# A change to a kernel

A Trainium2 kernel in raw Bass. Each change is traced through the code before it is run; then its result is given, and at the end why.

## The inputs

From the reference program:

~~~python
kernel_name = 'mk_gnn_ffn_d1_gnn_r32_87b2a9'
~~~

The reference program's inputs, by name, type and shape:

~~~text
x: float32 [3125, 256]
src: int32 [53125]
dst: int32 [53125]
L0_gnn_W: float32 [256, 256]
L0_gnn_att_src: float32 [4, 64]
L0_gnn_att_dst: float32 [4, 64]
L0_gnn_bias: float32 [256]
L0_ffn_W_ih: float32 [1024, 256]
L0_ffn_W_hh: float32 [1024, 256]
L0_ffn_b_ih: float32 [1024]
L0_ffn_b_hh: float32 [1024]
L0_ffn_W_lin: float32 [2, 256]
L0_ffn_b_lin: float32 [2]
L0_ffn_fw_att: float32 [1, 256]
L0_ffn_bw_att: float32 [1, 256]
~~~

## The kernel

This version passes the check below. Parts that the changes do not touch are left out, as marked.

~~~python
from contextlib import ExitStack
import numpy as np
import concourse.bass as bass
from concourse import mybir
F32 = mybir.dt.float32
F16 = mybir.dt.float16
BF16 = mybir.dt.bfloat16
I32 = mybir.dt.int32
ALU = mybir.AluOpType
ACT = mybir.ActivationFunctionType
AX = mybir.AxisListType
N = 3125
D = 256
HEADS, HD = 4, 64
EDGES = 53125
WIN = 125
NW = N // WIN
TILES = 18
UNIT = TILES * 128
HR = HD + 1
MSG = HEADS * HR
# ... lines 22 to 28 stand in the diff
SLOT_GATE = [0, 1, 2, 3, 6, 7, 4, 5]
TOL = 2.0 ** -20
EPS = 1e-5
SLOPE = 0.2
def build(nc, x, src, dst, gnn_w, att_src, att_dst, gnn_bias, w_ih, w_hh, b_ih, b_hh,
          w_lin, b_lin, fw_att, bw_att, out):
    ctx = ExitStack()
    def sb(name, shape, dt=F32):
        return ctx.enter_context(nc.sbuf_tensor(name, shape, dt))
# ... lines 38 to 41 left out
    with ctx:
        table = nc.dram_tensor("node_table", [N, ROW], F32).ap()
        dst_f = nc.dram_tensor("dst_f", [EDGES + UNIT], F32).ap()
        src_f = nc.dram_tensor("src_f", [EDGES + UNIT], F32).ap()
        x1 = sb("x1", [WIN, NW, D])
        hT = sb("hT", [128, 2 * (KS + 1) * CH])
        arena = sb("arena", [128, 8 * N])
        acc = sb("acc", [WIN, NW, ROW])
# ... lines 50 to 56 left out
        ad_l = sb("ad_l", [WIN, NW, HEADS])
        mx_l = sb("mx_l", [WIN, NW, HEADS])
        units_i = sb("units_i", [1, 2, SLOTS], I32)
        pairs_i = sb("pairs_i", [1, 1], I32)
        cell = sb("cell", [128, 2, CH])
        start_c = sb("start_c", [128, 2, CH])
        h_rows = hT[:, :].rearrange("p (a k c) -> p a k c", a=2, k=KS + 1)
        xproj = arena[:, :].rearrange("p (s k c) -> p s k c", s=8, k=KS)
        at = 0
        def carve(rows, size):
# ... lines 67 to 77 stand in the diff
        with ExitStack() as c1:
            def sb1(name, shape, dt=F32):
                return c1.enter_context(nc.sbuf_tensor(name, shape, dt))
            def sem1(name):
                return c1.enter_context(nc.semaphore(name))
            gw = sb1("gw", [128, 2, D])
            att = sb1("att", [WIN, 2, D])
            edge_i = sb1("edge_i", [WIN, 2, EDGES // WIN], I32)
            at = 2 * 8 * D
            edge_f = carve(WIN, 2 * (EDGES // WIN)).rearrange("p (a e) -> p a e", a=2)
            pad = sb1("pad", [128, 2, TILES])
            below = carve(WIN, EDGES // WIN)
# ... lines 90 to 105 left out
            uid = sb1("uid", [1, SLOTS])
# ... lines 107 to 112 left out
            x_in, w_in, e_in, att_in, lw_in, sm_in = map(sem1, ("x_in", "w_in", "e_in", "att_in", "lw_in", "sm_in"))
            pool_step, const_done, e_float, scratch = map(sem1, ("pool_step", "const_done", "e_float", "scratch"))
            dve_step, var_ready, sd_ready = map(sem1, ("dve_step", "var_ready", "sd_ready"))
            yn_ready, ynt_psum, ynt_ready, h_psum = map(sem1, ("yn_ready", "ynt_psum", "ynt_ready", "h_psum"))
            h_copied, logit_done, cnt_ready, fst_psum = map(sem1, ("h_copied", "logit_done", "cnt_ready", "fst_psum"))
            wt_psum, wt_copied, smt_psum, tab_out = map(sem1, ("wt_psum", "wt_copied", "smt_psum", "tab_out"))
# ... lines 119 to 127 left out
            def _(sp):
                sp.dma_start(edge_i[:, 0, :], dst.rearrange("(p e) -> p e", p=WIN)).then_inc(e_in, 16)
                sp.dma_start(edge_i[:, 1, :], src.rearrange("(p e) -> p e", p=WIN)).then_inc(e_in, 16)
                sp.dma_start(x1[:, :, :], x.rearrange("(w p) f -> p w f", p=WIN)).then_inc(x_in, 16)
                sp.wait_ge(e_float, 2)
                sp.dma_start(dst_f[0:EDGES].rearrange("(p e) -> p e", p=WIN), edge_f[:, 0, :]).then_inc(scratch, 16)
                sp.dma_start(src_f[0:EDGES].rearrange("(p e) -> p e", p=WIN), edge_f[:, 1, :]).then_inc(scratch, 16)
                sp.wait_ge(const_done, 1)
                sp.dma_start(dst_f[EDGES:EDGES + UNIT].rearrange("(p e) -> p e", p=128), pad[:, 0, :]).then_inc(scratch, 16)
                sp.dma_start(src_f[EDGES:EDGES + UNIT].rearrange("(p e) -> p e", p=128), pad[:, 1, :]).then_inc(scratch, 16)
                rows = table.rearrange("(w p) r -> p w r", p=WIN)
                for b in range(5):
                    sp.wait_ge(h_copied, 5 * b + 5)
                    sp.wait_ge(logit_done, 5 * b + 5)
                    sp.dma_start(rows[:, 5 * b:5 * b + 5, :], acc[:, 5 * b:5 * b + 5, :]).then_inc(tab_out, 16)
                sp.wait_ge(scratch, 64)
                sp.wait_ge(tab_out, 80)
            @block.gpsimd
            def _(pool):
                pool.memset(ident[:, :], 0.0).then_inc(pool_step, 1)
                pool.wait_ge(pool_step, 1)
                pool.affine_select(out=ident[:, :], in_=ident[:, :], compare_op=ALU.not_equal, fill=1.0, base=0,
                                   pattern=[[-1, 128]], channel_multiplier=1).then_inc(pool_step, 1)
# ... lines 151 to 153 left out
                pool.memset(acc[:, :, 0:MSG].rearrange("p w (h r) -> p w h r", h=HEADS)[:, :, :, HD:HR], 1.0).then_inc(pool_step, 1)
# ... lines 155 to 161 left out
                pool.memset(counts[:, NW:NW + 1], float(EDGES // WIN)).then_inc(pool_step, 1)
# ... lines 163 to 166 left out
            def _(act):
# ... lines 168 to 190 left out
            def _(dve):
                n = 0
                def chain(ins):
                    nonlocal n
                    n += 1
                    ins.then_inc(dve_step, 1)
                    dve.wait_ge(dve_step, n)
# ... lines 198 to 209 left out
                dve.tensor_scalar(tmp[:, 0, :], meanvar[:, :, 1], EPS, None, ALU.add).then_inc(var_ready, 1)
# ... lines 211 to 223 left out
                def normalise(w):
                    if w >= 5:
                        dve.wait_ge(ynt_psum, w - 4)
                    dve.tensor_scalar(yn[:, w % 5, :], x1[:, w, :], meanvar[:, w, 0:1], rstd[:, w:w + 1],
                                      ALU.subtract, ALU.mult).then_inc(yn_ready, 1)
                for w in range(3):
                    normalise(w)
                for w in range(NW):
# ... lines 232 to 237 left out
                    for j in range(2):
                        dve.tensor_tensor(prod[:, j, :].rearrange("p (h r) -> p h r", h=HEADS), h_w,
                                          att[:, j, :].rearrange("p (h r) -> p h r", h=HEADS), ALU.mult).then_inc(dve_step, 1)
# ... lines 241 to 244 left out
                    dve.tensor_reduce(acc[:, w, MSG:ROW], prod[:, 0, :].rearrange("p (h r) -> p h r", h=HEADS),
                                      AX.X, ALU.add).then_inc(logit_done, 1)
# ... lines 247 to 254 left out
                for s, m in enumerate(SLOT_GATE):
                    dve.tensor_tensor(biasT[:, s:s + 1], smallT[:, m:m + 1], smallT[:, 8 + m:9 + m], ALU.add).then_inc(dve_step, 1)
# ... lines 257 to 264 left out
                chain(dve.tensor_tensor_scan(uend[:, 0:NW], nblk[:, :], zer[:, :], 0.0, ALU.add, ALU.add))
                chain(dve.tensor_copy(ubeg[:, 1:NW + 1], uend[:, 0:NW]))
                chain(dve.tensor_tensor(cmp[:, :, 0:NW], uend[:, 0:NW].unsqueeze(1).to_broadcast([1, SLOTS, NW]),
                                        uid[:, :].unsqueeze(2).to_broadcast([1, SLOTS, NW]), ALU.is_le))
                chain(dve.tensor_reduce(uwin[:, :], cmp[:, :, 0:NW], AX.X, ALU.add))
                chain(dve.scalar_tensor_tensor(out=adj[:, :], in0=ubeg[:, :], scalar=-float(UNIT), in1=fst[:, :],
                                               op0=ALU.mult, op1=ALU.add))
                chain(dve.tensor_tensor(cmp[:, :, :], uwin[:, :].unsqueeze(2).to_broadcast([1, SLOTS, NW + 1]),
                                        wid[:, :].unsqueeze(1).to_broadcast([1, SLOTS, NW + 1]), ALU.is_equal))
                chain(dve.tensor_tensor(cmp[:, :, :], cmp[:, :, :], adj[:, :].unsqueeze(1).to_broadcast([1, SLOTS, NW + 1]), ALU.mult))
                chain(dve.tensor_reduce(uoff[:, :], cmp[:, :, :], AX.X, ALU.add))
                chain(dve.scalar_tensor_tensor(out=uoff[:, :], in0=uid[:, :], scalar=float(UNIT), in1=uoff[:, :],
                                               op0=ALU.mult, op1=ALU.add))
                chain(dve.tensor_scalar(uoff[:, :], uoff[:, :], float(EDGES), None, ALU.min))
# ... lines 279 to 285 stand in the diff
            @block.tensor
            def _(pe):
                pe.wait_ge(const_done, 1)
                pe.wait_ge(w_in, 16)
                def project(w):
                    pe.wait_ge(ynt_ready, w + 1)
                    if w >= 2:
                        pe.wait_ge(h_copied, w - 1)
                    for a in range(2):
                        last = pe.matmul(h_p[w % 2], ynT[:, w % 5, a, :], gw[:, a, :], start=(a == 0), stop=(a == 1))
                    last.then_inc(h_psum, 1)
                for w in range(NW):
# ... lines 298 to 300 left out
                    for a in range(2):
                        last = pe.transpose(yT_p[w % 2][:, a, :], yn[:, w % 5, 128 * a:128 * a + 128], ident[0:WIN, 0:WIN])
                    last.then_inc(ynt_psum, 1)
# ... lines 304 to 311 left out
                for g in range(8):
# ... lines 313 to 315 left out
                    for j in range(4):
                        m = 4 * half + j
                        last = pe.transpose(wT_p[g % 2][:, 128 * j:128 * j + 128],
                                            stage_w[g // 4][:, m, 128 * a:128 * a + 128], ident[:, :])
                    last.then_inc(wt_psum, 1)
        with ExitStack() as c2:
            def sb2(name, shape, dt=F32):
                return c2.enter_context(nc.sbuf_tensor(name, shape, dt))
            def sem2(name):
                return c2.enter_context(nc.semaphore(name))
            H18 = HEADS * TILES
            raw = [sb2(f"raw{q}", [2 * TILES, 128]) for q in range(2)]
            dst_x = [sb2(f"dst_x{q}", [H18, 128]) for q in range(2)]
# ... lines 329 to 335 stand in the diff
            vend = sb2("vend", [H18, 128])
            vrest = sb2("vrest", [128, HEADS, TILES])
            vT = sb2("vT", [128, TILES, 3 * HEADS + 1], BF16)
            absent = sb2("absent", [WIN, TILES])
            cand = sb2("cand", [WIN, HEADS, TILES])
            bmax = sb2("bmax", [WIN, HEADS])
# ... lines 342 to 348 stand in the diff
            shrink = sb2("shrink", [WIN, HEADS])
# ... lines 350 to 399 stand in the diff
                    sp.dma_start(raw[q][TILES:2 * TILES, :], src_f[bass.ds(off, UNIT)].rearrange("(i p) -> i p", p=128)).then_inc(edges_in[q], 16)
# ... lines 401 to 550 stand in the diff
                    chain(dve.tensor_tensor(zt[:, :], bmax[:, :], ad_w, ALU.add))
                    chain(dve.scalar_tensor_tensor(out=zt[:, :], in0=zt[:, :], scalar=SLOPE, in1=zt[:, :],
# ... lines 553 to 589 stand in the diff
            def sem3(name):
                return c3.enter_context(nc.semaphore(name))
            WB = 5
            gbias = sb3("gbias", [WIN, D])
            rden = sb3("rden", [WIN, NW, HEADS])
            stats3 = sb3("stats3", [WIN, WB, 6])
            mv3 = sb3("mv3", [WIN, WB, 2])
            var3 = sb3("var3", [WIN, WB])
# ... lines 598 to 603 left out
            (bias_in, rden_ready, x1_step, var3_ready, sd3_ready, y3_ready, y3T_psum, y3T_ready,
             proj_psum, proj_done, inv_ready, waited3) = map(sem3, ("bias_in", "rden_ready", "x1_step", "var3_ready",
# ... lines 606 to 612 left out
            def _(sp):
                sp.dma_start(gbias[:, :], gnn_bias.partition_broadcast(WIN)).then_inc(bias_in, 16)
            @block.scalar
            def _(act):
                with act.Fori(0, NW // WB) as b:
                    act.wait_ge(var3_ready, b + 1)
                    act.activation(sd3[:, :], var3[:, :], ACT.Sqrt).then_inc(sd3_ready, 1)
                    for i in range(WB):
                        act.wait_ge(y3T_psum, WB * b + i + 1)
                        act.activation(y3T[:, i, :, :], y3T_p[i % 2], ACT.Copy).then_inc(y3T_ready, 1)
            @block.vector
            def _(dve):
# ... lines 625 to 629 left out
                def body(b):
# ... lines 631 to 637 left out
                    def chain(ins):
                        nonlocal n
                        n += 1
                        ins.then_inc(x1_step, 1)
                        dve.wait_ge(x1_step, STEPS * b + n)
                    def win(t, i, size):
# ... lines 644 to 650 left out
                    dve.sem_inc(waited3, 1)
                    each(lambda i: dve.bn_stats(stats3[:, i, :], win(x1, i, D)))
                    dve.sem_inc(waited3, 1)
                    each(lambda i: dve.bn_aggr(mv3[:, i, :], stats3[:, i, :]))
                    dve.tensor_scalar(var3[:, :], mv3[:, :, 1], EPS, None, ALU.add).then_inc(var3_ready, 1)
# ... lines 656 to 661 left out
                    dve.tensor_tensor(inv3[:, :], inv3[:, :], t3[:, :], ALU.mult).then_inc(inv_ready, 1)
                    dve.wait_ge(inv_ready, b + 1)
                    for i in range(WB):
                        dve.tensor_scalar(y3[:, i, :], win(x1, i, D), mv3[:, i, 0:1], inv3[:, i:i + 1],
                                          ALU.subtract, ALU.mult).then_inc(y3_ready, 1)
                def evacuate(b):
                    for i in range(WB):
                        dve.wait_ge(proj_psum, WB * b + i + 1)
                        for j in range(2):
                            dst_v = xproj[:, 4 * j:4 * j + 4, :, bass.ds(5 * (WB * b + i), 5)].rearrange("p s k c -> p s c k")
                            for s in range(4):
                                dve.tensor_scalar(dst_v[:, s, :, :], proj_p[i % 2][j][:, s, :].rearrange("p (c k) -> p c k", c=5),
                                                  biasT[:, 4 * j + s:4 * j + s + 1], None, ALU.add).then_inc(proj_done, 1)
# ... lines 675 to 680 left out
            def _(pe):
                def project(b, i):
# ... lines 683 to 685 left out
                    for j in range(2):
                        for s in range(4):
                            m = SLOT_GATE[4 * j + s]
                            for a in range(2):
                                last = pe.matmul(proj_p[i % 2][j][:, s, :], wihT[:, a, 128 * m:128 * m + 128],
                                                 y3T[:, i, a, :], start=(a == 0), stop=(a == 1))
                    last.then_inc(proj_psum, 1)
                with pe.Fori(0, NW // WB) as b:
                    for i in range(WB):
# ... lines 695 to 697 left out
                        for a in range(2):
                            last = pe.transpose(y3T_p[i % 2][:, a, :], y3[:, i, 128 * a:128 * a + 128], ident[0:WIN, 0:WIN])
# ... lines 700 to 703 left out
        with ExitStack() as c4:
# ... lines 705 to 724 left out
            def phases(eng, step, reset, check):
# ... lines 726 to 738 left out
                with eng.If(flag > 0):
                    with eng.Fori(0, CH - 1) as r:
                        base = r * KS + (WARM + KS)
# ... lines 742 to 751 left out
            def _(sp):
                sp.wait_ge(again_ready, 1)
            @block.tensor
            def _(pe):
                pe.wait_ge(zeroed, 3)
                def step(n, row_in, row_out, k, lo, shift):
                    for q in range(2):
                        a, b = span(q, lo)
                        pe.wait_ge(h_ready[q], n + 1)
                        for s, m in enumerate(SLOT_GATE):
                            for kk in range(2):
                                last = pe.matmul(gates_p[q][:, s, 0:b - a], whhT[:, kk, 128 * m:128 * m + 128],
                                                 h_rows[:, kk, bass.ds(row_in, 1), a:b].rearrange("p k c -> p (k c)"),
                                                 start=(kk == 0), stop=(kk == 1))
                        last.then_inc(gates_psum[q], 1)
# ... lines 767 to 771 left out
            def _(act):
                def step(n, row_in, row_out, k, lo, shift):
                    for q in range(2):
                        a, b = span(q, lo)
                        g = gates[q][:, :, 0:b - a]
                        act.wait_ge(gates_sum[q], n + 1)
                        act.activation(g[:, 0:6, :], g[:, 0:6, :], ACT.Sigmoid).then_inc(sig_done[q], 1)
                        act.activation(g[:, 6:8, :], g[:, 6:8, :], ACT.Tanh).then_inc(tanh_done[q], 1)
                    for q in range(2):
                        a, b = span(q, lo)
                        act.wait_ge(cell_ready[q], n + 1)
                        act.activation(th[q][:, :, 0:b - a], cell[:, :, a:b], ACT.Tanh).then_inc(th_ready[q], 1)
                phases(act, step, None, None)
            @block.vector
            def _(dve):
# ... lines 787 to 794 left out
                def step(n, row_in, row_out, k, lo, shift):
                    for q in range(2):
                        a, b = span(q, lo)
                        g = gates[q][:, :, 0:b - a]
                        dve.wait_ge(gates_psum[q], n + 1)
                        dve.wait_ge(h_ready[q], n + 1)
                        dve.tensor_tensor(g, gates_p[q][:, :, 0:b - a],
                                          xproj[:, :, bass.ds(k, 1), a - shift:b - shift].rearrange("p s k c -> p s (k c)"),
                                          ALU.add).then_inc(gates_sum[q], 1)
                    for q in range(2):
                        a, b = span(q, lo)
                        g = gates[q][:, :, 0:b - a]
                        dve.wait_ge(sig_done[q], n + 1)
                        dve.tensor_tensor(fc[q][:, :, 0:b - a], g[:, 2:4, :], cell[:, :, a:b], ALU.mult).then_inc(cell_parts[q], 1)
                        dve.wait_ge(tanh_done[q], n + 1)
                        dve.tensor_tensor(ig[q][:, :, 0:b - a], g[:, 0:2, :], g[:, 6:8, :], ALU.mult).then_inc(cell_parts[q], 1)
                        dve.wait_ge(cell_parts[q], 2 * n + 2)
                        dve.tensor_tensor(cell[:, :, a:b], fc[q][:, :, 0:b - a], ig[q][:, :, 0:b - a], ALU.add).then_inc(cell_ready[q], 1)
                    for q in range(2):
                        a, b = span(q, lo)
                        g = gates[q][:, :, 0:b - a]
                        dve.wait_ge(th_ready[q], n + 1)
                        dve.tensor_tensor(hrow(row_out, a, b), g[:, 4:6, :], th[q][:, :, 0:b - a], ALU.mult).then_inc(h_ready[q], 1)
# ... lines 818 to 850 left out
        with ExitStack() as c5:
# ... lines 852 to 877 left out
            def _(sp):
                sp.dma_start(blin[:, :], b_lin.partition_broadcast(128)).then_inc(blin_in, 16)
                rows = out.rearrange("(w p) f -> p w f", p=WIN)
# ... lines 881 to 885 left out
            def _(pool):
                pool.memset(zeros, 0.0).then_inc(zero_ready, 1)
            @block.tensor
            def _(pe):
                pe.wait_ge(wdiff_ready, 2)
                for i, (k0, k1) in enumerate(blocks):
                    if i >= 4:
                        pe.wait_ge(mask_done, 2 * (i - 3))
                    for a in range(2):
                        last = pe.matmul(logit_p[i % 4][:, 0:(k1 - k0) * CH], wdiff[:, a, :],
# ... lines 896 to 899 left out
                for w in range(NW):
                    if w >= 4:
                        pe.wait_ge(x_done, w - 3)
                    for a in range(2):
                        last = pe.transpose(resT_p[w % 4][:, 128 * a:128 * a + 128], res[:, a, WIN * w:WIN * w + WIN], ident[:, :])
                    last.then_inc(resT_psum, 1)
            @block.scalar
            def _(act):
# ... lines 908 to 912 left out
            def _(dve):
                n = 0
                def chain(ins):
                    nonlocal n
                    n += 1
                    ins.then_inc(out_step, 1)
                    dve.wait_ge(out_step, n)
# ... lines 920 to 966 left out
~~~

## The check

Each version is built for the chip and then run in the instruction-level simulator with its race detector on. The run must end, and the outputs must be finite and agree with the reference within bounds. A version can fail by a data race, a semaphore race, a deadlock, NaN or inf, wrong values, a read of memory that it has not written, or a refusal by the build. The simulator fills memory that was never written with NaN and refuses most reads of bytes that still belong to an earlier tile.

## Change 1, to the kernel above

~~~diff
--- before.py
+++ after.py
@@ -22,7 +22,8 @@
 ROW = MSG + HEADS
 BIG = 1.0e30
 EXTRA = EDGES // UNIT
-SLOTS = NW + EXTRA + 4
+SPAN = 6
+SLOTS = NW + EXTRA + 8
 CH, KS = 125, 25
 WARM = 36
 HALF = [(0, 63), (63, CH)]
@@ -67,11 +68,11 @@
             nonlocal at
             at += size
             return arena[0:rows, at - size:at]
-        gath = [carve(128, TILES * ROW).rearrange("p (i r) -> p i r", i=TILES) for _ in range(2)]
-        onehot = [carve(128, TILES * WIN).rearrange("p (i n) -> p i n", i=TILES) for _ in range(2)]
-        onehot_h = [carve(128, TILES * WIN // 2).bitcast(BF16).rearrange("p (i n) -> p i n", i=TILES) for _ in range(2)]
-        onehotT = [carve(WIN, UNIT // 2).bitcast(BF16).rearrange("p (i e) -> p i e", i=TILES) for _ in range(2)]
-        node_id = hT[:, 0:N]
+        gath = [carve(128, TILES * ROW).rearrange("p (i r) -> p i r", i=TILES) for _ in range(3)]
+        onehot = [carve(128, TILES * 128).rearrange("p (i n) -> p i n", i=TILES) for _ in range(2)]
+        onehot_h = [carve(128, TILES * 128 // 2).bitcast(BF16).rearrange("p (i n) -> p i n", i=TILES) for _ in range(2)]
+        onehotT = [carve(128, UNIT // 2).bitcast(BF16).rearrange("p (i e) -> p i e", i=TILES) for _ in range(2)]
+        node_id = hT[:, 0:N + 3]
         stage_w = [arena[:, i * 8 * D:(i + 1) * 8 * D]
                    .rearrange("p (m d) -> p m d", m=8) for i in range(2)]
         bank = [ps(f"bank{i}") for i in range(8)]
@@ -279,7 +280,7 @@
                 chain(dve.tensor_copy(units_i[:, 1, :], uoff[:, :]))
                 chain(dve.tensor_scalar(uwin[:, :], uwin[:, :], float(NW - 1), None, ALU.min))
                 chain(dve.tensor_copy(units_i[:, 0, :], uwin[:, :]))
-                chain(dve.tensor_scalar(uid[:, :], uid[:, :], 2.0, 1.0, ALU.mult, ALU.add))
+                chain(dve.tensor_scalar(uid[:, :], uid[:, :], float(SPAN), 1.0, ALU.mult, ALU.add))
                 chain(dve.tensor_tensor(uwin[:, :], uend[:, NW - 1:NW].to_broadcast([1, SLOTS]), uid[:, :], ALU.is_gt))
                 chain(dve.tensor_reduce(pairs[:, :], uwin[:, :], AX.X, ALU.add))
                 dve.tensor_copy(pairs_i[:, :], pairs[:, :]).then_inc(units_done, 1)
@@ -329,7 +330,7 @@
             ends = [sb2(f"ends{q}", [H18, 129]) for q in range(2)]
             cut = [sb2(f"cut{q}", [H18, 128]) for q in range(2)]
             dst_p = [sb2(f"dst_p{q}", [128, TILES]) for q in range(2)]
-            src_p = [sb2(f"src_p{q}", [128, TILES], I32) for q in range(2)]
+            src_p = [sb2(f"src_p{t}", [128, TILES], I32) for t in range(3)]
             ident_h = sb2("ident_h", [128, 128], BF16)
             slog = sb2("slog", [128, HEADS, TILES])
             vmax = sb2("vmax", [H18, 128])
@@ -342,7 +343,7 @@
             zt = sb2("zt", [WIN, HEADS])
             mnew = sb2("mnew", [WIN, HEADS])
             mrest = sb2("mrest", [WIN, HEADS])
-            tab = sb2("tab", [WIN, 6 * HEADS], BF16)
+            tab = sb2("tab", [128, 6 * HEADS], BF16)
             ad_parts = sb2("ad_parts", [WIN, NW, 3 * HEADS], BF16)
             ad_rest = sb2("ad_rest", [WIN, NW, HEADS])
             dm = sb2("dm", [WIN, HEADS])
@@ -350,50 +351,54 @@
             by_edge = sb2("by_edge", [128, 2, TILES, HEADS])
             ez = sb2("ez", [128, TILES, HEADS])
             el = sb2("el", [128, TILES, HEADS])
-            prob = sb2("prob", [128, TILES, HEADS])
+            prob = [sb2(f"prob{q}", [128, TILES, HEADS]) for q in range(2)]
             edges_in = [sem2("edges_in0"), sem2("edges_in1")]
-            gathered = [sem2("gathered0"), sem2("gathered1")]
+            gathered = [sem2(f"gathered{t}") for t in range(3)]
             (prep_done, pidx_ready, idx_ready, oh_ready, oht_psum, oht_ready, slog_ready, slogT_ready, vend_ready,
              vT_psum, vT_ready, nmax_psum, tab_ready, dm_ready, shrink_ready, edge_psum, el_ready, prob_ready,
              msg_ready, agg_done, acc_done, set_once, ids_ready, dst_ready, ends_ready, gat_step, waited,
-             ident_ready, ohf_ready, adp_ready, cand_ready, mnew_ready, mx_kept, acc_shrunk, edge_step) = map(sem2, (
+             ident_ready, ohf_ready, adp_ready, cand_ready, mnew_ready, mx_kept, acc_shrunk, edge_step,
+             vmax_ready, split_step) = map(sem2, (
                  "prep_done", "pidx_ready", "idx_ready", "oh_ready", "oht_psum", "oht_ready", "slog_ready",
                  "slogT_ready", "vend_ready", "vT_psum", "vT_ready", "nmax_psum", "tab_ready", "dm_ready",
                  "shrink_ready", "edge_psum", "el_ready", "prob_ready", "msg_ready", "agg_done", "acc_done",
                  "set_once", "ids_ready", "dst_ready", "ends_ready", "gat_step", "waited", "ident_ready",
-                 "ohf_ready", "adp_ready", "cand_ready", "mnew_ready", "mx_kept", "acc_shrunk", "edge_step"))
+                 "ohf_ready", "adp_ready", "cand_ready", "mnew_ready", "mx_kept", "acc_shrunk", "edge_step",
+                 "vmax_ready", "split_step"))
             block = c2.enter_context(nc.Block())
             pidx_p = bank[0][:, 0:2 * TILES]
             slogT_p = bank[1][0:H18, 0:128]
             vT_p = bank[2][:, 0:H18].rearrange("p (h i) -> p h i", h=HEADS)
-            nmax_p = bank[3][0:WIN, 0:TILES * (3 * HEADS + 1)].rearrange("p (i h) -> p i h", i=TILES)
+            nmax_p = bank[3][:, 0:TILES * (3 * HEADS + 1)].rearrange("p (i h) -> p i h", i=TILES)
             edge_p = bank[4][:, 0:TILES * 6 * HEADS].rearrange("p (i h) -> p i h", i=TILES)
-            agg_p = bank[5][0:WIN, 0:MSG]
+            agg_p = bank[5][:, 0:MSG]
             def g_bank(u, q, g):
                 return (q + g) % 2
             GT = 6
             GROUPS = TILES // GT
-            oht_p = [bank[6 + b][0:WIN, :].bitcast(BF16)[:, 0:GT * 128] for b in range(2)]
+            oht_p = [bank[6 + b][:, :].bitcast(BF16)[:, 0:GT * 128] for b in range(2)]
             def after(eng, signal, count):
                 if not (isinstance(count, int) and count <= 0):
                     eng.wait_ge(signal, count)
-            def schedule(eng, index, spread, compute):
-                index(0, 0, 0)
-                index(1, 1, 0)
-                spread(0, 0, 0)
-                spread(1, 1, 0)
-                compute(0, 0, 0)
-                n_pairs = eng.value_load(pairs_i[0:1, 0:1], min_val=NW // 2, max_val=(NW + EXTRA) // 2)
-                with eng.Fori(0, n_pairs) as k:
-                    spread(2 * k + 2, 0, k + 1)
-                    compute(2 * k + 1, 1, k)
-                    spread(2 * k + 3, 1, k + 1)
-                    compute(2 * k + 2, 0, k + 1)
-            def nothing(u, q, turn):
+            def schedule(eng, index, spread, front, step, back):
+                for u in range(3):
+                    index(u, u)
+                for u in range(2):
+                    spread(u, u)
+                front(0, 0)
+                groups = eng.value_load(pairs_i[0:1, 0:1], min_val=(NW - 1) // SPAN, max_val=(NW + EXTRA) // SPAN)
+                with eng.Fori(0, groups) as k:
+                    for m in range(SPAN):
+                        step(SPAN * k + m, m, k)
+                back(eng.snap(groups * SPAN), 0)
+            def nothing(u, m):
                 pass
+            def turns(k, m, n):
+                return k * (SPAN // n) + (m // n + 1)
             @block.sync
             def _(sp):
-                def load(u, q, turn):
+                def load(u, m):
+                    q = m % 2
                     after(sp, prep_done, u - 1)
                     off = sp.value_load(units_i[0:1, 1, bass.ds(u, 1)], min_val=0, max_val=EDGES)
                     sp.dma_start(raw[q][0:TILES, :], dst_f[bass.ds(off, UNIT)].rearrange("(i p) -> i p", p=128)).then_inc(edges_in[q], 16)
@@ -401,150 +406,188 @@
                     for h in range(HEADS):
                         sp.dma_start(dst_x[q][TILES * h:TILES * h + TILES, :],
                                      dst_f[bass.ds(off, UNIT)].rearrange("(i p) -> i p", p=128)).then_inc(edges_in[q], 16)
-                load(0, 0, 0)
-                load(1, 1, 0)
-                schedule(sp, nothing, nothing, lambda u, q, turn: load(u + 2, q, turn + 1))
+                schedule(sp, load, nothing, nothing, lambda i, m, k: load(i + 3, m + 3), nothing)
             @block.gpsimd
             def _(pool):
-                pool.iota(node_id, pattern=[[1, N]], base=0, channel_multiplier=0,
+                pool.iota(node_id, pattern=[[1, N + 3]], base=0, channel_multiplier=0,
                           allow_small_or_imprecise_dtypes=True).then_inc(ids_ready, 1)
-                def gather(u, q, turn):
+                def gather(u, m):
+                    t = m % 3
                     pool.wait_ge(idx_ready, u + 1)
                     for j in range(GROUPS):
                         pool.wait_ge(agg_done, GROUPS * u + j + 1)
                         pool.sem_inc(waited, 1)
                         for i in range(GT * j, GT * j + GT):
-                            pool.indirect_dma_start(out=gath[q][:, i, :], out_offset=None, in_=table,
-                                                    in_offset=bass.IndirectOffsetOnAxis(src_p[q][:, i:i + 1], 0)
-                                                    ).then_inc(gathered[q], 16)
-                schedule(pool, nothing, nothing, gather)
+                            pool.indirect_dma_start(out=gath[t][:, i, :], out_offset=None, in_=table,
+                                                    in_offset=bass.IndirectOffsetOnAxis(src_p[t][:, i:i + 1], 0)
+                                                    ).then_inc(gathered[t], 16)
+                schedule(pool, nothing, nothing, gather, lambda i, m, k: gather(i + 1, m + 1), nothing)
             @block.scalar
             def _(act):
                 act.activation(ident_h[:, :], ident[:, :], ACT.Copy).then_inc(ident_ready, 1)
-                def spread(u, q, turn):
+                def spread(u, m):
+                    q = m % 2
                     after(act, edge_psum, u - 1)
                     for g in range(GROUPS):
                         act.wait_ge(oht_psum, GROUPS * u + g + 1)
-                        act.activation(onehotT[q][:, GT * g:GT * g + GT, :], oht_p[g_bank(u, q, g)].rearrange("p (i e) -> p i e", i=GT),
+                        act.activation(onehotT[q][:, GT * g:GT * g + GT, :], oht_p[(m + g) % 2].rearrange("p (i e) -> p i e", i=GT),
                                        ACT.Copy).then_inc(oht_ready, 1)
-                    act.wait_ge(agg_done, GROUPS * u + GROUPS)
-                    act.activation(onehot[q], onehot_h[q][:, :, :], ACT.Copy).then_inc(ohf_ready, 1)
-                def compute(u, q, turn):
+                    act.wait_ge(agg_done, GROUPS * u + 2 * GROUPS)
+                    act.activation(onehot[q], onehot_h[q], ACT.Copy).then_inc(ohf_ready, 1)
+                def front(u, m):
                     act.wait_ge(dm_ready, u + 1)
-                    after(act, acc_done, u)
+                    after(act, acc_shrunk, u)
                     act.activation(shrink[:, :], dm[:, :], ACT.Exp).then_inc(shrink_ready, 1)
                     act.wait_ge(el_ready, u + 1)
-                    act.activation(prob[:, :, :], el[:, :, :], ACT.Exp).then_inc(prob_ready, 1)
-                schedule(act, nothing, spread, compute)
+                    act.activation(prob[m % 2][:, :, :], el[:, :, :], ACT.Exp).then_inc(prob_ready, 1)
+                def step(i, m, k):
+                    front(i + 1, m + 1)
+                    spread(i + 2, m + 2)
+                schedule(act, nothing, spread, front, step, nothing)
             @block.tensor
             def _(pe):
-                pe.sem_inc(agg_done, 2 * GROUPS)
+                pe.sem_inc(agg_done, 3 * GROUPS)
                 pe.wait_ge(ident_ready, 1)
-                def index(u, q, turn):
-                    pe.wait_ge(edges_in[q], 96 * turn + 96)
+                def index(u, m, k=0):
+                    q = m % 2
+                    pe.wait_ge(edges_in[q], 96 * turns(k, m, 2))
                     after(pe, idx_ready, u)
                     pe.sem_inc(waited, 1)
                     pe.transpose(pidx_p, raw[q][:, :], ident[0:2 * TILES, 0:2 * TILES]).then_inc(pidx_ready, 1)
-                def spread(u, q, turn):
+                def spread(u, m):
+                    q = m % 2
                     pe.wait_ge(oh_ready, u + 1)
                     for g in range(GROUPS):
                         after(pe, oht_ready, GROUPS * u + g - 1)
                         pe.sem_inc(waited, 1)
                         for j in range(GT):
-                            last = pe.transpose(oht_p[g_bank(u, q, g)][:, 128 * j:128 * j + 128],
+                            last = pe.transpose(oht_p[(m + g) % 2][:, 128 * j:128 * j + 128],
                                                 onehot_h[q][:, GT * g + j, :], ident_h[:, :])
                         last.then_inc(oht_psum, 1)
-                def compute(u, q, turn):
+                def turn_logits(u, m):
                     pe.wait_ge(slog_ready, u + 1)
                     pe.transpose(slogT_p, slog[:, :, :].rearrange("p h i -> p (h i)"), ident[:, :]).then_inc(slogT_ready, 1)
-                    index(u + 2, q, turn + 1)
+                def turn_ends(u, m):
                     pe.wait_ge(vend_ready, u + 1)
                     pe.sem_inc(waited, 1)
                     pe.transpose(vT_p.rearrange("p h i -> p (h i)"), vend[:, :], ident[0:H18, 0:H18]).then_inc(vT_psum, 1)
+                def tile_maxima(u, m):
                     pe.wait_ge(vT_ready, u + 1)
                     pe.sem_inc(waited, 1)
                     for i in range(TILES):
-                        last = pe.matmul(nmax_p[:, i, :], onehot_h[q][:, i, :], vT[:, i, :], start=True, stop=True)
+                        last = pe.matmul(nmax_p[:, i, :], onehot_h[m % 2][:, i, :], vT[:, i, :], start=True, stop=True)
                     last.then_inc(nmax_psum, 1)
+                def expand(u, m):
                     pe.wait_ge(tab_ready, u + 1)
                     pe.wait_ge(oht_ready, GROUPS * u + GROUPS)
                     pe.sem_inc(waited, 1)
                     for i in range(TILES):
-                        last = pe.matmul(edge_p[:, i, :], onehotT[q][:, i, :], tab[:, :], start=True, stop=True)
+                        last = pe.matmul(edge_p[:, i, :], onehotT[m % 2][:, i, :], tab[:, :], start=True, stop=True)
                     last.then_inc(edge_psum, 1)
-                    after(pe, acc_done, u)
-                    pe.wait_ge(ohf_ready, u + 1)
+                def add_up(u, m, g):
+                    if g == 0:
+                        after(pe, acc_done, u + 1)
+                        pe.wait_ge(ohf_ready, u + 1)
+                    pe.wait_ge(msg_ready, GROUPS * u + g + 1)
+                    for i in range(GT * g, GT * g + GT):
+                        last = pe.matmul(agg_p, onehot[m % 2][:, i, :], gath[m % 3][:, i, 0:MSG], start=(i == 0), stop=(i == TILES - 1))
+                    last.then_inc(agg_done, 1)
+                def front(u, m):
+                    turn_logits(u, m)
+                    turn_ends(u, m)
+                    tile_maxima(u, m)
+                    expand(u, m)
+                def step(i, m, k):
+                    turn_logits(i + 1, m + 1)
+                    add_up(i, m, 0)
+                    turn_ends(i + 1, m + 1)
+                    add_up(i, m, 1)
+                    tile_maxima(i + 1, m + 1)
+                    add_up(i, m, 2)
+                    expand(i + 1, m + 1)
+                    spread(i + 2, m + 2)
+                    index(i + 3, m + 3, k)
+                def back(u, m):
                     for g in range(GROUPS):
-                        pe.wait_ge(msg_ready, GROUPS * u + g + 1)
-                        for i in range(GT * g, GT * g + GT):
-                            last = pe.matmul(agg_p, onehot[q][:, i, :], gath[q][:, i, 0:MSG], start=(i == 0), stop=(i == TILES - 1))
-                        last.then_inc(agg_done, 1)
-                schedule(pe, index, spread, compute)
+                        add_up(u, m, g)
+                schedule(pe, index, spread, front, step, back)
             @block.vector
             def _(dve):
                 for q in range(2):
                     dve.memset(ends[q][:, :], 1.0).then_inc(set_once, 1)
                 dve.memset(vT[:, :, :], 1.0).then_inc(set_once, 1)
-                dve.wait_ge(set_once, 3)
+                dve.memset(tab[:, :], 0.0).then_inc(set_once, 1)
+                dve.wait_ge(set_once, 4)
                 dve.wait_ge(ids_ready, 1)
-                CHAIN = 11
+                dve.sem_inc(acc_done, 1)
                 dve.tensor_copy(ad_parts[:, :, 0:HEADS], ad_l[:, :, :]).then_inc(set_once, 1)
-                dve.wait_ge(set_once, 4)
+                dve.wait_ge(set_once, 5)
                 dve.tensor_tensor(ad_rest[:, :, :], ad_l[:, :, :], ad_parts[:, :, 0:HEADS], ALU.subtract).then_inc(set_once, 1)
-                dve.wait_ge(set_once, 5)
+                dve.wait_ge(set_once, 6)
                 dve.tensor_copy(ad_parts[:, :, HEADS:2 * HEADS], ad_rest[:, :, :]).then_inc(set_once, 1)
-                dve.wait_ge(set_once, 6)
+                dve.wait_ge(set_once, 7)
                 dve.tensor_tensor(ad_parts[:, :, 2 * HEADS:3 * HEADS], ad_rest[:, :, :], ad_parts[:, :, HEADS:2 * HEADS],
                                   ALU.subtract).then_inc(set_once, 1)
-                dve.wait_ge(set_once, 7)
-                def index(u, q, turn):
-                    dve.wait_ge(pidx_ready, u + 1)
-                    dve.tensor_copy(dst_p[q][:, :], pidx_p[:, 0:TILES]).then_inc(dst_ready, 1)
-                    dve.tensor_copy(src_p[q][:, :], pidx_p[:, TILES:2 * TILES]).then_inc(idx_ready, 1)
-                def spread(u, q, turn):
-                    win = dve.value_load(units_i[0:1, 0, bass.ds(u, 1)], min_val=0, max_val=NW - 1)
-                    dve.wait_ge(dst_ready, u + 1)
-                    dve.wait_ge(agg_done, GROUPS * u + GROUPS)
-                    dve.tensor_tensor(onehot_h[q][:, :, :], dst_p[q][:, :].unsqueeze(2).to_broadcast([128, TILES, WIN]),
-                                      node_id[:, bass.ds(win * WIN, WIN)].unsqueeze(1).to_broadcast([128, TILES, WIN]),
-                                      ALU.is_equal).then_inc(oh_ready, 1)
-                    dve.wait_ge(edges_in[q], 96 * turn + 96)
-                    dve.tensor_tensor(ends[q][:, 1:128], dst_x[q][:, 1:128], dst_x[q][:, 0:127], ALU.not_equal).then_inc(ends_ready, 1)
-                    dve.wait_ge(ends_ready, u + 1)
-                    dve.tensor_scalar(cut[q][:, :], ends[q][:, 0:128], -BIG, None, ALU.mult).then_inc(prep_done, 1)
-                def compute(u, q, turn):
-                    win = dve.value_load(units_i[0:1, 0, bass.ds(u, 1)], min_val=0, max_val=NW - 1)
+                dve.wait_ge(set_once, 8)
+                def window(u):
+                    return dve.value_load(units_i[0:1, 0, bass.ds(u, 1)], min_val=0, max_val=NW - 1)
+                def of(t, win, size):
+                    return t[:, bass.ds(win, 1), 0:size].rearrange("p w r -> p (w r)")
+                def stepper(signal, count, u):
                     n = 0
                     def chain(ins):
                         nonlocal n
                         n += 1
-                        ins.then_inc(gat_step, 1)
-                        dve.wait_ge(gat_step, CHAIN * u + n)
-                    def parts(out3, value, rest):
-                        chain(dve.tensor_copy(out3[0], value))
-                        chain(dve.tensor_tensor(rest, value, out3[0], ALU.subtract))
-                        chain(dve.tensor_copy(out3[1], rest))
-                        return dve.tensor_tensor(out3[2], rest, out3[1], ALU.subtract)
-                    ad_w = ad_l[:, bass.ds(win, 1), :].rearrange("p w h -> p (w h)")
-                    mx_w = mx_l[:, bass.ds(win, 1), :].rearrange("p w h -> p (w h)")
-                    acc_w = acc[:, bass.ds(win, 1), 0:MSG].rearrange("p w r -> p (w r)")
-                    acc_wh = acc_w.rearrange("p (h r) -> p h r", h=HEADS)
-                    adp_w = ad_parts[:, bass.ds(win, 1), :].rearrange("p w h -> p (w h)")
-                    dve.wait_ge(gathered[q], 16 * TILES * (turn + 1))
-                    dve.tensor_copy(slog[:, :, :], gath[q][:, :, MSG:ROW].rearrange("p i h -> p h i")).then_inc(slog_ready, 1)
-                    dve.tensor_scalar(tab[:, 0:3 * HEADS], adp_w, 1.0, None, ALU.mult).then_inc(adp_ready, 1)
+                        assert n <= count
+                        ins.then_inc(signal, 1)
+                        dve.wait_ge(signal, count * u + n)
+                    return chain
+                def parts(chain, out3, value, rest):
+                    chain(dve.tensor_copy(out3[0], value))
+                    chain(dve.tensor_tensor(rest, value, out3[0], ALU.subtract))
+                    chain(dve.tensor_copy(out3[1], rest))
+                    return dve.tensor_tensor(out3[2], rest, out3[1], ALU.subtract)
+                def index(u, m):
+                    dve.wait_ge(pidx_ready, u + 1)
+                    dve.tensor_copy(dst_p[m % 2][:, :], pidx_p[:, 0:TILES]).then_inc(dst_ready, 1)
+                    dve.tensor_copy(src_p[m % 3][:, :], pidx_p[:, TILES:2 * TILES]).then_inc(idx_ready, 1)
+                def spread(u, m, win):
+                    q = m % 2
+                    dve.wait_ge(dst_ready, u + 1)
+                    after(dve, ohf_ready, u - 1)
+                    after(dve, nmax_psum, u - 1)
+                    after(dve, oht_psum, GROUPS * u - GROUPS)
+                    dve.tensor_tensor(onehot_h[q], dst_p[q][:, :].unsqueeze(2).to_broadcast([128, TILES, 128]),
+                                      node_id[:, bass.ds(win * WIN, 128)].unsqueeze(1).to_broadcast([128, TILES, 128]),
+                                      ALU.is_equal).then_inc(oh_ready, 1)
+                def run_ends(u, m, k=0):
+                    q = m % 2
+                    dve.wait_ge(edges_in[q], 96 * turns(k, m, 2))
+                    dve.tensor_tensor(ends[q][:, 1:128], dst_x[q][:, 1:128], dst_x[q][:, 0:127], ALU.not_equal).then_inc(ends_ready, 1)
+                    dve.wait_ge(ends_ready, u + 1)
+                    dve.tensor_scalar(cut[q][:, :], ends[q][:, 0:128], -BIG, None, ALU.mult).then_inc(prep_done, 1)
+                def logits(u, m, k=0):
+                    dve.wait_ge(gathered[m % 3], 16 * TILES * turns(k, m, 3))
+                    dve.tensor_copy(slog[:, :, :], gath[m % 3][:, :, MSG:ROW].rearrange("p i h -> p h i")).then_inc(slog_ready, 1)
+                def run_maxima(u, m):
                     dve.wait_ge(slogT_ready, u + 1)
                     dve.wait_ge(prep_done, u + 1)
-                    chain(dve.tensor_tensor_scan(vmax[:, :], cut[q][:, :], slogT_p, -BIG, ALU.add, ALU.max))
-                    dve.tensor_tensor(vend[:, :], vmax[:, :], ends[q][:, 1:129], ALU.mult).then_inc(vend_ready, 1)
-                    index(u + 2, q, turn + 1)
+                    dve.tensor_tensor_scan(vmax[:, :], cut[m % 2][:, :], slogT_p, -BIG, ALU.add, ALU.max).then_inc(vmax_ready, 1)
+                    dve.wait_ge(vmax_ready, u + 1)
+                    dve.tensor_tensor(vend[:, :], vmax[:, :], ends[m % 2][:, 1:129], ALU.mult).then_inc(vend_ready, 1)
+                def split_maxima(u, m):
                     dve.wait_ge(vT_psum, u + 1)
-                    parts([vT[:, :, HEADS * j:HEADS * j + HEADS].rearrange("p i h -> p h i") for j in range(3)],
+                    parts(stepper(split_step, 3, u),
+                          [vT[:, :, HEADS * j:HEADS * j + HEADS].rearrange("p i h -> p h i") for j in range(3)],
                           vT_p, vrest[:, :, :]).then_inc(vT_ready, 1)
+                def node_maxima(u, m, win):
+                    chain = stepper(gat_step, 7, u)
+                    ad_w, mx_w, adp_w = of(ad_l, win, HEADS), of(mx_l, win, HEADS), of(ad_parts, win, 3 * HEADS)
+                    dve.tensor_scalar(tab[0:WIN, 0:3 * HEADS], adp_w, 1.0, None, ALU.mult).then_inc(adp_ready, 1)
                     dve.wait_ge(nmax_psum, u + 1)
-                    dve.tensor_reduce(cand[:, :, :], nmax_p[:, :, 0:3 * HEADS].rearrange("p i (j h) -> p h i j", j=3),
+                    dve.tensor_reduce(cand[:, :, :], nmax_p[0:WIN, :, 0:3 * HEADS].rearrange("p i (j h) -> p h i j", j=3),
                                       AX.X, ALU.add).then_inc(cand_ready, 1)
-                    dve.tensor_scalar(absent[:, :], nmax_p[:, :, 3 * HEADS], 0.0, -BIG, ALU.is_equal, ALU.mult).then_inc(cand_ready, 1)
+                    dve.tensor_scalar(absent[:, :], nmax_p[0:WIN, :, 3 * HEADS], 0.0, -BIG, ALU.is_equal, ALU.mult).then_inc(cand_ready, 1)
                     dve.wait_ge(cand_ready, 2 * u + 2)
                     chain(dve.tensor_tensor(cand[:, :, :], cand[:, :, :], absent[:, :].unsqueeze(1).to_broadcast([WIN, HEADS, TILES]), ALU.add))
                     chain(dve.tensor_reduce(bmax[:, :], cand[:, :, :], AX.X, ALU.max))
@@ -553,37 +596,65 @@
                                                    op0=ALU.mult, op1=ALU.max))
                     dve.tensor_tensor(mnew[:, :], zt[:, :], mx_w, ALU.max).then_inc(mnew_ready, 1)
                     dve.wait_ge(mnew_ready, u + 1)
-                    parts([tab[:, HEADS * j:HEADS * j + HEADS] for j in range(3, 6)], mnew[:, :], mrest[:, :]).then_inc(tab_ready, 1)
+                    parts(chain, [tab[0:WIN, HEADS * j:HEADS * j + HEADS] for j in range(3, 6)], mnew[:, :], mrest[:, :]).then_inc(tab_ready, 1)
                     dve.tensor_tensor(dm[:, :], mx_w, mnew[:, :], ALU.subtract).then_inc(dm_ready, 1)
                     dve.wait_ge(dm_ready, u + 1)
                     dve.tensor_scalar(mx_w, mnew[:, :], 1.0, None, ALU.mult).then_inc(mx_kept, 1)
-                    dve.wait_ge(shrink_ready, u + 1)
-                    dve.tensor_tensor(acc_wh, acc_wh, shrink[:, :].unsqueeze(2).to_broadcast([WIN, HEADS, HR]), ALU.mult).then_inc(acc_shrunk, 1)
+                def weights(u, m):
+                    chain = stepper(edge_step, 4, u)
                     dve.wait_ge(edge_psum, u + 1)
-                    edge_steps(u, q)
-                    dve.wait_ge(prob_ready, u + 1)
-                    for j in range(GROUPS):
-                        rows = gath[q][:, GT * j:GT * j + GT, 0:MSG].rearrange("p i (h r) -> p i h r", h=HEADS)
-                        dve.tensor_tensor(rows, rows, prob[:, GT * j:GT * j + GT, :].unsqueeze(3).to_broadcast([128, GT, HEADS, HR]),
-                                          ALU.mult).then_inc(msg_ready, 1)
-                    dve.wait_ge(acc_shrunk, u + 1)
-                    dve.wait_ge(agg_done, GROUPS * u + 3 * GROUPS)
-                    dve.tensor_tensor(acc_w, acc_w, agg_p, ALU.add).then_inc(acc_done, 1)
-                    assert n == CHAIN, n
-                def edge_steps(u, q):
-                    n = 0
-                    def chain(ins):
-                        nonlocal n
-                        n += 1
-                        ins.then_inc(edge_step, 1)
-                        dve.wait_ge(edge_step, 4 * u + n)
                     chain(dve.tensor_reduce(by_edge[:, :, :, :], edge_p.rearrange("p i (g j h) -> p g i h j", g=2, j=3), AX.X, ALU.add))
                     chain(dve.tensor_tensor(ez[:, :, :], slog[:, :, :].rearrange("p h i -> p i h"), by_edge[:, 0, :, :], ALU.add))
                     flat = ez[:, :, :].rearrange("p i h -> p (i h)")
                     chain(dve.scalar_tensor_tensor(out=flat, in0=flat, scalar=SLOPE, in1=flat, op0=ALU.mult, op1=ALU.max))
                     chain(dve.tensor_tensor(ez[:, :, :], ez[:, :, :], by_edge[:, 1, :, :], ALU.subtract))
                     dve.tensor_scalar(el[:, :, :], ez[:, :, :], 0.0, None, ALU.min).then_inc(el_ready, 1)
-                schedule(dve, index, spread, compute)
+                def messages(u, m, j):
+                    if j == 0:
+                        dve.wait_ge(prob_ready, u + 1)
+                    rows = gath[m % 3][:, GT * j:GT * j + GT, 0:MSG].rearrange("p i (h r) -> p i h r", h=HEADS)
+                    dve.tensor_tensor(rows, rows, prob[m % 2][:, GT * j:GT * j + GT, :].unsqueeze(3).to_broadcast([128, GT, HEADS, HR]),
+                                      ALU.mult).then_inc(msg_ready, 1)
+                def shrink_sum(u, m, win):
+                    acc_wh = of(acc, win, MSG).rearrange("p (h r) -> p h r", h=HEADS)
+                    dve.wait_ge(shrink_ready, u + 1)
+                    dve.tensor_tensor(acc_wh, acc_wh, shrink[:, :].unsqueeze(2).to_broadcast([WIN, HEADS, HR]), ALU.mult).then_inc(acc_shrunk, 1)
+                def grow_sum(u, m, win):
+                    acc_w = of(acc, win, MSG)
+                    dve.wait_ge(acc_shrunk, u + 1)
+                    dve.wait_ge(agg_done, GROUPS * u + 4 * GROUPS)
+                    dve.tensor_tensor(acc_w, acc_w, agg_p[0:WIN, :], ALU.add).then_inc(acc_done, 1)
+                def first_spread(u, m):
+                    spread(u, m, window(u))
+                    run_ends(u, m)
+                def front(u, m):
+                    logits(u, m)
+                    run_maxima(u, m)
+                    split_maxima(u, m)
+                    node_maxima(u, m, window(u))
+                    weights(u, m)
+                def step(i, m, k):
+                    logits(i + 1, m + 1, k)
+                    messages(i, m, 0)
+                    win0, win1, win2 = window(i), window(i + 1), window(i + 2)
+                    run_maxima(i + 1, m + 1)
+                    messages(i, m, 1)
+                    shrink_sum(i, m, win0)
+                    split_maxima(i + 1, m + 1)
+                    messages(i, m, 2)
+                    spread(i + 2, m + 2, win2)
+                    node_maxima(i + 1, m + 1, win1)
+                    run_ends(i + 2, m + 2, k)
+                    grow_sum(i, m, win0)
+                    weights(i + 1, m + 1)
+                    index(i + 3, m + 3)
+                def back(u, m):
+                    for j in range(GROUPS):
+                        messages(u, m, j)
+                    win = window(u)
+                    shrink_sum(u, m, win)
+                    grow_sum(u, m, win)
+                schedule(dve, index, first_spread, front, step, back)
         with ExitStack() as c3:
             def sb3(name, shape, dt=F32):
                 return c3.enter_context(nc.sbuf_tensor(name, shape, dt))
~~~

### Trace

1. The hunks, in the diff's order.
 - Constants: `SPAN = 6`, `SLOTS = NW + EXTRA + 8`.
 - Arena: `gath` in three buffers, one-hots widened from 125 to 128 columns, `onehotT` on 128 rows, `node_id` N + 3 wide.
 - Count: `uid` is scaled by SPAN, so `pairs_i` now counts groups of six.
 - Tiles: three `src_p`, `tab` on 128 rows, two `prob`.
 - Semaphores: three `gathered`, new `vmax_ready` and `split_step`. PSUM views of banks 3, 5, 6 and 7 go to 128 partitions.
 - `schedule`: index for units 0 to 2, spread for 0 and 1, front, a loop of six steps, then back. `turns` gives the round counts.
 - Sync: `load` becomes the index callback. Its explicit calls for 0 and 1 disappear.
 - The GpSimd and ScalarE bodies are fitted to the new `schedule`, and the TensorE and VectorE bodies are cut into pieces and skewed by one unit, with `agg_done` seeded at 9 and `acc_done` at 1.

2. Sizes. EXTRA = 53125 // 2304 = 23, so SLOTS = 25 + 23 + 8 = 56. Groups are at most 48 // 6 = 8, so the last loop unit is 47 and `index(i + 3)` reaches slot 50, which is below 56. If U is the number of used units, groups = ceil((U - 1) / 6), since `uend > 6j + 1` is counted. Unit 0 is covered by front and the last by back at 6 * groups, so every used unit is reached.

3. Arena. In fp32 words: `gath` 3 * 18 * 264 = 14256, `onehot` 2 * 2304 = 4608, `onehot_h` 2 * 1152 = 2304, `onehotT` 2 * 1152 = 2304. The sum is 23472, against 8 * 3125 = 25000. `hT` has 2 * 26 * 125 = 6500 columns, so 3128 fit. Window 24 reads columns 3000 to 3127, all written by the iota of N + 3. The space closes; SBUF growth elsewhere is a few hundred bytes.

4. Operands. `tab[:, :]` rows 125 to 127 are zeroed by the new memset and waited for through `set_once` 4, before the transposed one-hot with 128 rows meets them. `nmax_p` uses 18 * 13 = 234 columns and `agg_p` 260, both within the 512 of one bank that the Trainium skill's PSUM page allows. Nothing illegal shows.

5. Triple buffering. Does `index(i + 3)` overwrite `src_p[i % 3]` while `gather(i)` still uses it? The earlier `logits(i)` waited for `gathered[i % 3]` at its full count, 16 * 18 per round. With turns(0, 0, 3) = 1 and turns(0, 3, 3) = 2 the counts are 288 and 576, so that reuse is ordered.

6. The prologue on sync. `schedule(sp, load, nothing, ...)` runs `for u in range(3): index(u, u)`, so load(0, 0), load(1, 1), load(2, 2). The first line of `load` after `q` is `after(sp, prep_done, u - 1)`. For u = 0 the count is -1 and for u = 1 it is 0, and both are skipped. For u = 2 the count is 1, so the queue waits for `prep_done >= 1` before any of the six DMAs of unit 2. Who raises `prep_done` to 1?

7. The only increment of `prep_done` is the last line of `run_ends` on VectorE: `dve.tensor_scalar(cut[q]..., ALU.mult).then_inc(prep_done, 1)`. It is called from `first_spread` and from `step`. The hunks and the kernel's listing together print the whole of this vector body, so no other increment lies in it.

8. The prologue on VectorE. `schedule(dve, index, first_spread, ...)` emits index(0), index(1), index(2), and only then first_spread(0). `index(2, 2)` starts with `dve.wait_ge(pidx_ready, 3)`. So `prep_done` stays 0 until `pidx_ready` reaches 3.

9. The prologue on TensorE. index(0) waits for `edges_in[0] >= 96 * turns(0, 0, 2)`, that is 96. index(1) waits for `edges_in[1] >= 96`. index(2) has q = 0 and turns(0, 2, 2) = 0 * 3 + (1 + 1) = 2, so it waits for `edges_in[0] >= 192`. Only its transpose makes `pidx_ready` 3.

10. What can `edges_in[0]` hold? load(0) issues two DMAs into `raw[0]` and four into `dst_x[0]`, 6 * 16 = 96. load(1) uses `edges_in[1]`. The second 96 comes from load(2) alone. The cycle is then: SP holds load(2) for `prep_done` 1; VectorE holds first_spread(0) behind `pidx_ready` 3; TensorE holds the third index transpose for `edges_in[0]` 192; that needs load(2).

11. Does another engine or an initial count break it? The seeds are `agg_done` (9) and `acc_done` (1); neither is `prep_done`, `pidx_ready` or `edges_in`. ScalarE waits in spread(0) for `oht_psum`, which needs `oh_ready` from the blocked VectorE. GpSimd can finish gather(0), as `idx_ready` reaches 2 and `agg_done` is 9, and raises nothing the cycle needs. In the version before, TensorE and VectorE emitted `index(u + 2)` inside compute, after spread(0) had raised `prep_done`; moving it into the prologue closes the loop. The waits are unconditional, so every schedule stops here.

12. Does something fail earlier? Up to this point the phase runs the iota, `ident_h`, the `set_once` chain, loads 0 and 1, two index transposes and gather 0. The buffers differ and each handoff is waited: `idx_ready` between the two uses of bank 0, `pidx_ready` before each copy. `edges_in[0]` has only load(0) adding to it.

13. The later skew, briefly. `shrink` is rewritten only after `acc_shrunk`; `prob` alternates and `el_ready` follows a `grow_sum` wait; `tab` is rewritten after `weights` of the previous unit saw `edge_psum`. `agg_p` for the next unit waits for `acc_done`, i + 1 with the seed. These close, but none is reached.

14. Weighing: the one fault found is the prologue cycle of steps 6 to 10, certain in both count and order. The build steps checked offer no refusal and no race precedes it. The forecast is that the run stops in the attention phase with SP, TensorE and VectorE waiting on one another.

Verdict before the run: it deadlocks (chance of passing: 3 in 100).

### Result

The version deadlocked.

~~~text
DeadlockException: Deadlock detected!
simulate(): machine quiescent with 18 timeline(s) still parked — deadlock:
  core 0 I-1655: parked on SemWait { wait: SyncWait { sync_type: semaphore, id: 135, ant_name: Some("oht_psum"), wait_mode: sem_ge_imm, wait_value: Some(1), wait_reg: None }, receive_overhead_ns: 8 }
  core 0 I-1863: parked on SemWait { wait: SyncWait { sync_type: semaphore, id: 126, ant_name: Some("edges_in0"), wait_mode: sem_ge_imm, wait_value: Some(192), wait_reg: None }, receive_overhead_ns: 12 }
  core 0 I-2728: parked on SemWait { wait: SyncWait { sync_type: semaphore, id: 132, ant_name: Some("pidx_ready"), wait_mode: sem_ge_imm, wait_value: Some(3), wait_reg: None }, receive_overhead_ns: 7 }
[cut]
~~~

## Trying a fix

Steps 6 to 10 found it: TensorE's `edges_in0` 192, VectorE's `pidx_ready` 3 and ScalarE's `oht_psum` 1 are parked; the message is cut before any SP line. `index(2, 2)` must follow both spreads, which also keeps it from overwriting two-buffered `dst_p[0]` before `spread(0)` reads it.

~~~diff
--- before.py
+++ after.py
@@ -382,8 +382,9 @@
                     eng.wait_ge(signal, count)
             def schedule(eng, index, spread, front, step, back):
-                for u in range(3):
+                for u in range(2):
                     index(u, u)
                 for u in range(2):
                     spread(u, u)
+                index(2, 2)
                 front(0, 0)
                 groups = eng.value_load(pairs_i[0:1, 0:1], min_val=(NW - 1) // SPAN, max_val=(NW + EXTRA) // SPAN)
~~~

`first_spread(0)` now needs only units 0 and 1, so `prep_done` reaches 1 and `load(2, 2)` can bring `edges_in[0]` to 192. The order matches the loop, where `spread(i + 2)` precedes `index(i + 3)`. Callbacks and counts stay the same, and no storage is added. The risk left is a fault in the skewed loop that the deadlock hid; its waits, recounted for the first rounds and the steady state, close. Chance of passing: 84 in 100.

The patched version passed the check.

The run confirms that this order ends the deadlock and passes with the skewed loop exercised; the patched version was not run on a chip. The patch cures the fault. "must follow both spreads" is false: only `spread(0, 0)` has to come before `index(2, 2)`. The extra order puts unit 2's index copy, and so `gather(2)`, behind `spread(1, 1)`; placing `index(2, 2)` between the spreads would free that.

## Why change 1 failed

The rule comes from the code: a queue blocked at a `wait_ge` issues nothing behind it, so a load that waits for a release cannot be needed by a step emitted before that release. Before the change, `schedule` emitted both spreads ahead of any `index(u + 2)`, which stood inside `compute`; that order protected the release through `prep_done` and the read of `dst_p[0]`.

The cycle is closed by the code's own waits, and the Trainium skill's page on hangs lists unsatisfiable semaphore waits as a cause, so a chip would hang as well (not run).

The trace in hindsight. The forecast was right, by the real cause; steps 6 to 10 decided it, and step 11 also foresaw ScalarE's wait. Step 5 checked the reuse of `src_p` only: with two `dst_p` buffers, the prologue's `index(2, 2)` would also have overwritten unit 0's numbers before `spread(0, 0)` read them, a second fault behind the deadlock. Step 12 leaves out gather 1: its waits, `idx_ready` 2 and `agg_done` up to 6, are met. Step 13 is false in "`agg_p` for the next unit waits for `acc_done`, i + 1 with the seed": `add_up` waits for `u + 1`, so unit i + 1 waits for i + 2, which the seed and units 0 to i supply. Its conclusion stands. The deadlock alone leaves the later skew and most operand checks unexercised; the patched version runs them with only the prologue's order changed.

To carry over. When a prologue is deepened by one more prefetched unit, trace each queue's first buffer reuse: the extra load may wait for a release that another engine emits only after the step needing that load.
